# A change to a kernel

A Trainium2 kernel in raw Bass. Each change is traced through the code before it is run; then its result is given, and at the end why.

## The inputs

From the reference program:

~~~python
kernel_name = 'mk_xattn_ffn_d2_seqx_r8_1f17cd'
~~~

The reference program's inputs, by name, type and shape:

~~~text
x: float32 [8, 128, 512]
ctx_4096: float32 [8, 128, 512]
mask_1x1xSxS2_ff0: float32 [1, 1, 128, 128]
L0_xattn_Wq: float32 [512, 512]
L0_xattn_bq: float32 [512]
L0_xattn_Wk: float32 [512, 512]
L0_xattn_bk: float32 [512]
L0_ffn_W: float32 [512, 512]
L0_ffn_b: float32 [512]
L0_ffn_A: float32 [64, 512]
L0_ffn_B: float32 [512, 64]
L0_ffn_gate_w: float32 [4, 512]
L0_ffn_gate_b: float32 [4]
L1_xattn_q_proj_w: float32 [4096, 512]
L1_xattn_k_proj_w: float32 [1024, 512]
L1_xattn_v_proj_w: float32 [1024, 512]
L1_xattn_o_proj_w: float32 [512, 4096]
L1_xattn_q_norm_w: float32 [128]
L1_xattn_k_norm_w: float32 [128]
L1_ffn_gate_w: int32 [512, 1792]
L1_ffn_gate_z: int32 [4, 1792]
L1_ffn_gate_s: float32 [4, 1792]
L1_ffn_up_w: int32 [512, 1792]
L1_ffn_up_z: int32 [4, 1792]
L1_ffn_up_s: float32 [4, 1792]
L1_ffn_down_w: int32 [1792, 512]
L1_ffn_down_z: int32 [14, 512]
L1_ffn_down_s: float32 [14, 512]
~~~

## The kernel

This version passes the check below. Parts that the changes do not touch are left out, as marked.

~~~python
from contextlib import ExitStack
import concourse.bass as bass
from concourse import mybir
F32 = mybir.dt.float32
F32R = mybir.dt.float32r
I32 = mybir.dt.int32
ALU = mybir.AluOpType
ACT = mybir.ActivationFunctionType
AX_X = mybir.AxisListType.X
P = 128
T = 8
HALF = T // 2
D = 512
KT = D // P
TOK = T * P
# ... lines 16 to 36 left out
def cross_attention_ffn(nc, x, ctx, ctxT, wk0, wq0, bqk, wkey, wffn, wval, agT, bTb, gate_b, norm_w, mask,
                        wqo, ffn_w, ffn_z, ffn_s, out):
    with ExitStack() as stack:
        def sb(name, shape, dt=F32):
            return stack.enter_context(nc.sbuf_tensor(name, shape, dt))
        def sem(name):
            return stack.enter_context(nc.semaphore(name))
        resid = sb("resid", [P, T, D])
        xnT_hi = sb("xnT_hi", [P, KT, TOK], F32R)
        xnT_lo = sb("xnT_lo", [P, KT, TOK], F32R)
# ... lines 47 to 70 left out
        down_s = sb("down_s", [P, 2, KT])
# ... lines 72 to 84 left out
        scr = nc.dram_tensor("block_bounce", (2, KT, 32, KT, 2 * P), F32, kind="Internal").ap()
# ... lines 86 to 89 left out
        QUART = KT * TOK
# ... lines 91 to 96 left out
        hmT = kv[0:RMAX + 1, o + T * RMAX:o + T * RMAX + TOK]
        o += T * RMAX + TOK
# ... lines 99 to 103 left out
        GATE, UP, DOWN = (slice(k * D, (k + 1) * D) for k in range(3))
# ... lines 105 to 107 left out
        def gated(par):
            a = 4 * UW + par * TOK
            return kv[:, a:a + TOK]
        accT = kv[:, 2 * QUART:3 * QUART].rearrange("p (c n) -> p c n", c=KT)
        upped, tmp_a, tmp_b, tmp_c = (kv[:, 3 * QUART + k * TOK:3 * QUART + (k + 1) * TOK] for k in range(4))
# ... lines 113 to 115 left out
        def unit_h(par, part):
            a = (2 * par + part) * TOK
            return split[:, 2:4, :].rearrange("p b n -> p (b n)")[:, a:a + TOK]
# ... lines 119 to 154 left out
        def tile(t):
            return slice(t * P, (t + 1) * P)
# ... lines 157 to 169 left out
        pair = [stack.enter_context(nc.psum_tensor(f"pair{i}", [P, 2 * D], F32)) for i in range(4)]
        bank = [pair[i // 2][:, i % 2 * D:(i % 2 + 1) * D] for i in range(8)]
# ... lines 172 to 252 left out
        s_it = sem("item_product")
        s_tv = sem("item_taken_by_vector")
        s_ta = sem("item_taken_by_scalar")
        s_u3 = sem("up_summed_in_bank")
        s_fa = sem("first_unit_added_by_gpsimd")
        s_si = sem("silu")
        s_hm = sem("hidden")
        s_hh = sem("hidden_hi")
        s_hl = sem("hidden_lo")
        s_pa = sem("down_added_from_a")
        s_pb = sem("down_added_from_b")
        s_oc = sem("out_copied")
        s_po = sem("out_added_by_gpsimd")
        s_ot = sem("sum_transposed")
        s_out = sem("stored")
        block = stack.enter_context(nc.Block())
        def lo_done(eng, c):
            if isinstance(c, int) and c < WQ0 and c % 3:
                eng.wait_ge(s_loc, c - c // 3)
            elif isinstance(c, int) and c < WQ0:
                eng.wait_ge(s_lo, c // 3 + 1)
            elif isinstance(c, int) and c < WGRP + KT:
                eng.wait_ge(s_lo, c - WQ0 + KT + 1)
            elif isinstance(c, int) and c == WGRP + POOL_EARLY:
                eng.wait_ge(s_lo, WGRP + KT - WQ0 + KT + 1)
            elif isinstance(c, int) and c < WGRP + LATE:
                eng.wait_ge(s_elo, c - WGRP - KT + 1 - (c > WGRP + POOL_EARLY))
            else:
                eng.wait_ge(s_lo, c - WQ0 + KT + 1 - (LATE - KT - 1))
        def at(p, k):
            return k if p is None else BODY * p + k
        def unit_at(p, k):
            return k if p is None else 2 * p + k
        VALUES_AT = {-6: (11,), -5: (12,), -4: (13,), -3: (14,), -2: (15,)}
        EARLY_CHUNKS = {-5: (4, 5), -4: (6, 7), -1: (8, 9)}
        POOL_EARLY = 8
# ... lines 289 to 297 stand in the diff
        def item(n, pos):
# ... lines 299 to 305 stand in the diff
            return 12 + len(V_POS) * (n - 2) + V_POS.index(pos) + 1
        def by_scalar(n, pos):
            if isinstance(n, int) and n == 1:
                return 8 + sum(k != 3 for k in A_POS if k <= pos)
            return 11 + len(A_POS) * (n - 2) + A_POS.index(pos) + 1
        def half(h):
# ... lines 312 to 318 stand in the diff
            return gated(e // 2)[:, half(e % 2)]
        @block.sync
        def _(sp):
            def load(c, src):
                if c >= FIRST + RING:
                    lo_done(sp, c - RING)
                sp.dma_start(chunk_raw(c), src).then_inc(s_first[c] if c < FIRST else s_raw[c % RING], 16)
            for k in range(KT):
                load(3 * k, wk0[k])
                for h in range(2):
                    load(3 * k + 1 + h, ctxT[k, :, h * D:(h + 1) * D])
                if k in (1, 2):
                    half = slice(HALF * (k - 1), HALF * k)
                    sp.dma_start(resid[:, half, :], x[half].rearrange("b p d -> p b d")).then_inc(s_x[k - 1], 16)
            for dst, src in ((bias, bqk), (nw, norm_w), (mask_sb, mask), (gb, gate_b.to_broadcast([P, NR])),
                             (gds, ffn_s)):
                sp.dma_start(dst[:], src).then_inc(s_small, 16)
            for c in range(WQ0, WGRP):
                w, c0 = [(w, c0) for w, c0 in ((wq0, WQ0), (wkey, WKEY), (wffn, WFFN), (wval, WVAL))
                         if c >= c0][-1]
                load(c, w[c - c0])
                if c == WKEY - 1:
                    sp.dma_start(ctxn, ctx.rearrange("b p d -> p b d")).then_inc(s_ctxn, 16)
                if c == WFFN - 1:
                    sp.wait_ge(s_pv0, T)
                    sp.dma_start(ag_sb, agT).then_inc(s_lora, 16)
# ... lines 345 to 350 left out
            def bounce_columns(c):
                return slice(0 if c < STEPS else P, 2 * P if c >= PLAG else P)
            def bounce_write(c):
# ... lines 354 to 360 left out
                for quad in range(KT):
                    rows = slice(32 * quad, 32 * (quad + 1))
# ... lines 363 to 390 left out
            for j in range(-LEAD, STEPS - 2):
                step(j)
                if j in FIRST_UNITS:
                    par, which = FIRST_UNITS[j]
                    sp.wait_ge(s_c, T * -(-(par + 1) * 2 * UW // TOK))
# ... lines 396 to 411 left out
        def _(pool):
# ... lines 413 to 424 left out
            def ln_rstd(k, h):
                n = 2 * k + h
                first, end = LN_GROUPS[h] if k == 3 else (HALF * h, HALF * (h + 1))
                cols, size = slice(first, end), end - first
# ... lines 429 to 457 left out
            def sub(i, p, cols, done):
                n, par = unit_at(p, i), i % 2
# ... lines 460 to 469 left out
            def hidden_lo(i, p):
                n, par = unit_at(p, i), i % 2
                pool.wait_ge(s_hh, n + 1)
                pool.tensor_tensor(unit_h(par, 1), hidden, as32(unit_h(par, 0)), ALU.subtract).then_inc(s_hl, 1)
            def add_down(i, p, c):
                n = unit_at(p, i)
                if c == 0:
                    pool.wait_ge(s_ta, by_scalar(n + 1, 9))
                else:
                    pool.wait_ge(s_ta, by_scalar(n + 2, 3))
                tmp, done = (tmp_a, s_pa) if c == 0 else (tmp_b, s_pb)
                pool.tensor_tensor(accT[:, c, :], accT[:, c, :], tmp, ALU.add).then_inc(done, 1)
# ... lines 482 to 497 left out
            def step(j, p):
                def valid(k):
                    return 0 <= k and (p is not None or k < STEPS)
                if valid(j + 3):
                    i = j + 3
                    pool.wait_ge(s_ri, at(p, i) + 1)
                    pool.tensor_tensor(heads(prob[:]), heads(prob[:]), over(rinv[:, 0:REP], P), ALU.mult)\
# ... lines 505 to 552 left out
            for e, (dst, tmp, h) in enumerate((dst, tmp, h) for h in range(2)
                                              for dst, tmp in ((gated(0), tmp_a), (upped, tmp_b))):
                pool.wait_ge(s_ta, 2 * e + 2)
                pool.tensor_tensor(dst[:, half(h)], dst[:, half(h)], tmp[:, half(h)], ALU.add).then_inc(s_fa, 1)
# ... lines 557 to 563 left out
            def last_added(e, h, c):
                tmp, done = (tmp_a, s_pa) if c == 0 else (tmp_c, s_pb)
                pool.wait_ge(s_ta, by_scalar(LAST, 9) + 2 + e)
                pool.wait_ge(done, LAST - 1)
                pool.tensor_tensor(accT[:, c, half(h)], accT[:, c, half(h)], tmp[:, half(h)], ALU.add)\
                    .then_inc(done, 1)
            pool.wait_ge(s_ta, by_scalar(LAST, 9) + 1)
            pool.tensor_tensor(accT[:, 3, :], accT[:, 3, :], tmp_b, ALU.add).then_inc(s_pb, 1)
            for e, (h, c) in enumerate(((0, 0), (0, 3), (1, 0))):
                last_added(e, h, c)
            for e, t in enumerate(OUT_POOL):
# ... lines 575 to 577 left out
        def _(act):
            def hi(c):
# ... lines 580 to 584 left out
                act.activation(chunk_dst(c, 0), chunk_raw(c), ACT.Copy).then_inc(s_hi, 1)
            def ln_hi(k, t, keep=False):
# ... lines 587 to 589 left out
                if keep:
                    act.activation(xnT32[:, :, tile(t)], src, ACT.Copy)
                act.activation(xnT_hi[:, :, tile(t)], src, ACT.Copy).then_inc(s_xhi, 1)
# ... lines 593 to 598 left out
            for n in range(4 * KT):
# ... lines 600 to 602 left out
                dst = (k0T, q0T)[is_q]
                act.activation(dst[:, m, h * D:(h + 1) * D], bank[KQ_BANK[n % 6]][:], ACT.Identity,
# ... lines 605 to 614 left out
            for b in range(T):
                act.wait_ge(s_nm0, b // HALF + 1)
                act.activation(p0[:, tile(b)], bank[4 + b // HALF][:, tile(b % HALF)], ACT.Exp,
                               bias=nmax[:, b:b + 1], scale=SCALE0, accum_out=rsum[:, b:b + 1]).then_inc(s_ex0, 1)
            for h in range(2):
                act.wait_ge(s_pt0, HALF * (h + 1))
                act.activation(p0T[h][:], bank[h][:], ACT.Copy).then_inc(s_pe0, 1)
            def squares(src, par, s_done):
                for h in range(REP):
                    done = act.activation(sq[:, tile(h)], src[:, tile(h)], ACT.Square, scale=float(P) ** -0.5,
# ... lines 625 to 627 left out
            for m in range(2 * T + 2):
# ... lines 629 to 637 left out
                if m >= 2:
# ... lines 639 to 641 left out
                    act.activation(keyT.rearrange("p (g n) -> p g n", g=NKV)[:, g0:g0 + REP, tile(n % T)],
                                   heads(bank[2 + n % 2][:]), ACT.Copy, scale=wqk[:, 0:1]).then_inc(s_ke, 1)
# ... lines 644 to 649 left out
            for h in range(2):
                act.wait_ge(s_ht, HALF * (h + 1))
                act.activation(hmT[0:RMAX, h * D:(h + 1) * D], bank[4 + h][0:RMAX, :], ACT.Copy).then_inc(s_he, 1)
# ... lines 653 to 655 left out
            def copy_values(m):
                act.wait_ge(s_v, m + 1)
                vb, t = divmod(m, T)
                act.activation(val[:, t * NKV * P + vb * D:t * NKV * P + (vb + 1) * D], bank[6 + m % 2][:],
                               ACT.Copy).then_inc(s_ve1, 1)
# ... lines 661 to 666 left out
            def weight_hi(n, p):
# ... lines 668 to 676 left out
                act.activation(chunk_dst(WGRP + n, 0), raw[:, n % 2, :], ACT.Copy).then_inc(s_wh, 1)
            def step(j, p):
                def valid(k):
                    return 0 <= k and (p is not None or k < STEPS)
                if valid(j):
# ... lines 682 to 684 left out
                    act.activation(aoT_hi[:], bank[6][:], ACT.Copy).then_inc(s_ah, 1)
# ... lines 686 to 702 left out
                if valid(j + LEAD - 1):
# ... lines 704 to 707 left out
                    act.activation(by_head(headT[:]), landed(i, 0), ACT.Copy).then_inc(s_qt, 1)
                if valid(j + 2):
# ... lines 710 to 713 left out
                    act.activation(vcur_hi[:], val[:, bass.ds(g * P + (i % T) * NKV * P, P)], ACT.Copy)\
                        .then_inc(s_vh, 1)
                if p is None and j == STEPS - 3:
                    for t in range(2):
                        ln_hi(3, t)
                if valid(j + 2):
                    i = j + 2
                    act.wait_ge(s_br, 16 * (at(p, i) + PLAG + 1))
                    if p is not None or i >= 1:
                        act.wait_ge(s_e, at(p, i))
                    act.activation(by_head(probT_hi[:]), landed(i + PLAG, 1), ACT.Copy).then_inc(s_pt, 1)
                if valid(j + 4):
                    i = j + 4
                    act.wait_ge(s_mx, at(p, i) + 1)
                    if p is not None or i >= 1:
                        act.wait_ge(s_tp, at(p, i))
                    for h in range(REP):
                        done = act.activation(prob[:, tile(h)], bank[2 + i % 2][:, tile(h)], ACT.Exp,
                                              bias=nmax[:, h:h + 1], accum_out=rsum[:, h:h + 1])
                    done.then_inc(s_ex, 1)
            def ready(i, p, cols, part, done):
                act.activation(unit_w(i % 2, part), unit_raw(i % 2, 1)[:, cols].bitcast(I32), ACT.Copy).then_inc(done, 1)
            def gate_ready(i, p):
                act.wait_ge(s_sg, unit_at(p, i) + 1)
                if i < 2 and p is None:
                    act.wait_ge(s_a, STEPS - T * (1 - i))
                else:
                    act.wait_ge(s_it, 4 * KT if p is None and i == 2 else item(unit_at(p, i) - 2, 5))
                ready(i, p, GATE, 0, s_ug)
# ... lines 743 to 749 stand in the diff
                if p is not None or i >= 2:
                    act.wait_ge(s_it, item(unit_at(p, i), 3))
                ready(i, p, DOWN, 2, s_ud)
            for j in range(-LEAD, WARM):
                step(j, None)
            with act.Fori(0, STEPS // BODY - 1) as p:
                for j in range(WARM, WARM + BODY):
                    step(j, p)
            for j in range(STEPS - BODY + WARM, STEPS):
                step(j, None)
                if j == STEPS - 9:
                    gate_ready(0, None)
                if j == STEPS - 8:
                    up_ready(0, None)
                if j == STEPS - 7:
                    down_ready(0, None)
                if j == STEPS - 5:
                    gate_ready(1, None)
                if j == STEPS - 2:
                    for t in range(2, HALF):
                        ln_hi(3, t)
                if j == STEPS - 4:
                    act.wait_ge(s_ri, STEPS)
                    act.activation(rsum[:, 0:1], rsum[:, 0:1], ACT.Silu)
            def scales(i, p):
                act.activation(gu_s[:, i % 2, :], gds[:, bass.ds(unit_at(p, i), 1), 0:2 * KT], ACT.Copy)\
                    .then_inc(s_gs, 1)
            def down_scales(i, p):
                act.activation(down_s[:, i % 2, :], gds[:, bass.ds(unit_at(p, i), 1), 2 * KT:3 * KT], ACT.Copy)\
                    .then_inc(s_ds, 1)
            def first(h, which):
                src, dst, tmp = ((0, 1), gated(0), tmp_a) if which == 0 else ((6, 4) if h == 0 else (0, 4), upped, tmp_b)
                if which == 0 and h == 1:
                    src = (1, 2)
                for k in range(2):
                    act.wait_ge(s_it, 2 * KT * h + KT * which + k + 1)
                    act.activation((dst, tmp)[k][:, half(h)], bank[src[k]][:], ACT.Copy,
                                   scale=gu_s[:, 0, KT * which + k:KT * which + k + 1]).then_inc(s_ta, 1)
            def silu(i, p, cols=slice(0, TOK)):
# ... lines 789 to 795 stand in the diff
                act.activation(unit_h(par, 0), hidden, ACT.Copy).then_inc(s_hh, 1)
            def unit(i, p):
                n, par = unit_at(p, i), i % 2
                act.wait_ge(s_gs, n + 1)
                take(i, p, 0, gated(par), gu_s[:, par, 0:1])
                hidden_hi(i - 1, p)
                up_ready(i, p)
                if not skipped(i, p, 3):
                    first_sum = p is None and i == 2
                    if i == 2:
                        act.wait_ge(s_ds, 1)
                    elif p is not None or i >= 4:
                        act.wait_ge(s_pb, n - 3)
                    take(i, p, 3, accT[:, 3, :] if first_sum else tmp_b, down_s[:, par, 3:4])
                if p is not None or i >= 2:
                    act.wait_ge(s_tv, by_vector(n, 1))
                down_ready(i, p)
                act.wait_ge(s_ta, by_scalar(n, 0 if skipped(i, p, 3) else 3))
                down_scales(i, p)
                if p is not None or i < LAST:
                    scales(i + 1, p)
                take(i, p, 6, upped, gu_s[:, par, KT:KT + 1])
                act.wait_ge(s_tv, by_vector(n, 5))
                silu(i, p)
                if p is not None or i < LAST:
                    gate_ready(i + 1, p)
                act.wait_ge(s_ds, n)
# ... lines 823 to 826 left out
                take(i, p, 9, accT[:, 0, :] if p is None and i == 1 else tmp_a, down_s[:, 1 - par, 0:1])
# ... lines 828 to 830 left out
            first(0, 0)
            for t in range(HALF, HALF + 2):
                ln_hi(3, t)
            for t in range(HALF + 2, T):
                ln_hi(3, t)
            first(0, 1)
            down_scales(0, None)
            scales(1, None)
            act.wait_ge(s_tv, 2)
            silu(0, None, half(0))
            first(1, 0)
            first(1, 1)
            act.wait_ge(s_tv, 5)
            silu(0, None, half(1))
            for i in range(1, 4):
                unit(i, None)
            with act.Fori(0, UNITS // 2 - 3) as p:
                for u in range(2):
                    unit(u + 4, p)
            for i in range(UNITS - 2, UNITS):
                unit(i, None)
            def last_hi(h):
                act.wait_ge(s_hm, UNITS + 1 + h)
                act.activation(unit_h(LAST % 2, 0)[:, half(h)], hidden[:, half(h)], ACT.Copy).then_inc(s_hh, 1)
            last_hi(0)
            take(LAST, None, 9, tmp_a, down_s[:, 1 - LAST % 2, 0:1])
# ... lines 857 to 863 stand in the diff
                if e == 0:
                    act.wait_ge(s_pa, LAST - 1)
                act.activation((tmp_a if c == 0 else tmp_c)[:, half(h)], bank[last_bank(c, h)][:], ACT.Copy,
                               scale=down_s[:, LAST % 2, c:c + 1]).then_inc(s_ta, 1)
            for e, t in enumerate(OUT_POOL):
                act.wait_ge(s_ot, t + 1)
                act.activation(out_tmp(e), bank[out_bank(t)][:], ACT.Copy).then_inc(s_oc, 1)
        @block.vector
        def _(dve):
            def ln_tile_stats(t):
                dve.bn_stats(st[:, t, :], resid[:, t, :]).then_inc(s_st, 1)
            def ln_stats(k, h, first=None, end=None, done=0):
                first, end = HALF * h if first is None else first, HALF * (h + 1) if end is None else end
                for t in range(first + done, end):
                    ln_tile_stats(t)
                ln_aggr(k, first, end)
            def ln_aggr(k, first, end):
                for t in range(first, end):
                    dve.wait_ge(s_st, T * k + t + 1)
                    dve.bn_aggr(mv[:, t, :], st[:, t, :]).then_inc(s_ag, 1)
            def ln_norm(k, t):
                n = T * k + t
                group = [h for h, (first, _) in enumerate(LN_GROUPS) if t >= first][-1] if k == 3 else t // HALF
                dve.wait_ge(s_rstd, 2 * k + group + 1)
                if n >= 2 and k != 3:
                    dve.wait_ge(s_xt, n - 1)
                dve.tensor_scalar(ln_buf(k, t), resid[:, t, :], mv[:, t, 0:1], rstd[:, t:t + 1],
                                  ALU.subtract, ALU.mult).then_inc(s_xn, 1)
# ... lines 892 to 910 left out
            dve.tensor_tensor(wqk[:], nw[:, 0:1], nw[:, 1:2], ALU.mult).then_inc(s_wqk, 1)
# ... lines 912 to 915 left out
            for h in range(2):
                cols = slice(HALF * h, HALF * (h + 1))
# ... lines 918 to 920 left out
                dve.tensor_scalar(nmax[:, cols], rinv[:, cols], -SCALE0, None, ALU.mult).then_inc(s_nm0, 1)
            dve.wait_ge(s_nm0, 2)
            for h in range(2):
                cols = slice(HALF * h, HALF * (h + 1))
                dve.wait_ge(s_ex0, HALF * (h + 1))
                dve.reciprocal(rinv[:, cols], rsum[:, cols]).then_inc(s_ri0, 1)
            def key_norm(n):
# ... lines 928 to 932 left out
                dve.tensor_tensor(heads(norm[:, n % 2, :]), heads(bank[6 + n % 2][:]), over(rms[:, n % 2, :], P),
                                  ALU.mult).then_inc(s_kn, 1)
            for b in range(T):
# ... lines 936 to 939 left out
                dve.scalar_tensor_tensor(out=resid[:, b, :], in0=bank[PV_BANK[b % 4]][:], scalar=rinv[:, b:b + 1],
                                         in1=resid[:, b, :], op0=ALU.mult, op1=ALU.add).then_inc(s_at0, 1)
# ... lines 942 to 958 left out
            for h in range(2):
                cols = slice(HALF * h, HALF * (h + 1))
# ... lines 961 to 974 left out
            for r in range(1, NR):
                rows = slice(RANKS[r - 1], RANKS[r])
                dve.tensor_tensor(hs[:, :, rows], hs[:, :, rows],
                                  ind[:, :, r - 1:r].to_broadcast([P, T, RANKS[r] - RANKS[r - 1]]), ALU.mult)\
# ... lines 979 to 997 left out
            def step(j, p):
# ... lines 999 to 1021 left out
                if valid(j + 4):
# ... lines 1023 to 1026 left out
                    for h in range(REP):
                        cur = bank[2 + i % 2][:, tile(h)]
                        done = dve.scalar_tensor_tensor(out=cur, in0=cur, scalar=rms[:, i % 4, h:h + 1],
                                                        in1=mask_sb[:], op0=ALU.mult, op1=ALU.add)
# ... lines 1031 to 1035 left out
                        .then_inc(s_mx, 1)
            for j in range(-LEAD, WARM):
                step(j, None)
                for n in EARLY_CHUNKS.get(j, ()):
                    if n != POOL_EARLY:
                        early_lo(n)
            with dve.Fori(0, STEPS // BODY - 1) as p:
                for j in range(WARM, WARM + BODY):
                    step(j, p)
            for j in range(STEPS - BODY + WARM, STEPS):
                if j == STEPS - 3:
                    for t in range(HALF):
                        ln_norm(3, t)
                if j == STEPS - 1:
                    for t in range(HALF, HALF + 2):
                        ln_norm(3, t)
                step(j, None)
                if j >= STEPS - 7:
                    dve.wait_ge(s_add, T + j)
                    ln_tile_stats(j - STEPS + 7)
                if j == STEPS - 4:
                    ln_aggr(3, 0, HALF)
                if j == STEPS - 3:
                    for t in range(2):
                        ln_lo(3, t)
                if j == STEPS - 2:
                    ln_aggr(3, HALF, HALF + 2)
# ... lines 1063 to 1069 stand in the diff
                done.then_inc(s_u3 if in_place else s_tv, 1)
            def take_down(i, p, pos, c, first):
                n = unit_at(p, i)
                owner = n - (1 if pos > 4 else 2)
                scale = down_s[:, (i - (1 if pos > 4 else 2)) % 2, c:c + 1]
# ... lines 1075 to 1081 stand in the diff
                dve.tensor_tensor(hidden[:, cols], src, gated(i % 2)[:, cols], ALU.mult).then_inc(s_hm, 1)
            def unit(i, p):
                n, par = unit_at(p, i), i % 2
                g = gated(par)
                def scale(k):
                    return gu_s[:, par, k:k + 1]
                dve.wait_ge(s_gs, n + 1)
                if not skipped(i, p, 1):
                    take_down(i, p, 1, 2, p is None and i == 2)
                for pos, k in ((2, 1), (4, 2), (5, 3)):
                    if k == 1:
                        dve.wait_ge(s_ta, by_scalar(n, 0))
                    else:
                        dve.wait_ge(s_tv, by_vector(n, 2 if k == 2 else 4))
                    take(i, p, pos, g, scale(k), g)
                for pos, k in ((7, 1), (8, 2)):
                    if k == 1:
                        dve.wait_ge(s_ta, by_scalar(n, 6))
                    else:
                        dve.wait_ge(s_tv, by_vector(n, 7))
                    take(i, p, pos, upped, scale(KT + k), upped)
# ... lines 1103 to 1114 stand in the diff
                cur = bank[src][:]
                done = dve.scalar_tensor_tensor(out=cur if in_place else dst[:, half(h)], in0=cur,
                                                scalar=gu_s[:, 0, KT * which + k:KT * which + k + 1],
                                                in1=dst[:, half(h)], op0=ALU.mult, op1=ALU.add)
                done.then_inc(s_u3 if in_place else s_tv, 1)
            ln_aggr(3, T - 2, T - 1)
            ln_norm(3, T - 2)
            add_out(STEPS - 1, None)
            dve.wait_ge(s_add, T + STEPS)
            ln_stats(3, 1, first=T - 1)
            ln_lo(3, HALF)
            ln_lo(3, HALF + 1)
            ln_norm(3, T - 1)
            for t in range(HALF + 2, T):
                ln_lo(3, t)
            g0 = gated(0)
            dve.wait_ge(s_gs, 1)
            for h in range(2):
                dve.wait_ge(s_fa, 2 * h + 1)
                first_take(h, 2, (2, 3)[h], g0)
                dve.wait_ge(s_tv, 3 * h + 1)
                first_take(h, 3, (3, 7)[h], g0)
                dve.wait_ge(s_fa, 2 * h + 2)
                first_take(h, 2, 5, upped)
                dve.wait_ge(s_tv, 3 * h + 3)
                first_take(h, 3, 6, upped, in_place=True)
                dve.wait_ge(s_u3, h + 1)
                dve.wait_ge(s_si, h + 1)
                times_silu(0, half(h), bank[6][:], None)
            for i in range(1, 4):
                unit(i, None)
            with dve.Fori(0, UNITS // 2 - 3) as p:
                for u in range(2):
                    unit(u + 4, p)
# ... lines 1149 to 1157 stand in the diff
                dve.wait_ge(s_u3, UNITS + 1 + h)
                dve.wait_ge(s_si, UNITS + 1)
                times_silu(LAST, half(h), cur, None)
            def last_lo(h):
                dve.wait_ge(s_hh, UNITS + h)
                dve.tensor_tensor(unit_h(LAST % 2, 1)[:, half(h)], hidden[:, half(h)],
                                  as32(unit_h(LAST % 2, 0)[:, half(h)]), ALU.subtract).then_inc(s_hl, 1)
# ... lines 1165 to 1179 stand in the diff
                dve.scalar_tensor_tensor(out=dst, in0=bank[last_bank(c, h)][:], scalar=down_s[:, LAST % 2, c:c + 1],
                                         in1=dst, op0=ALU.mult, op1=ALU.add).then_inc(s_tv, 1)
            for t in range(T):
                if t not in OUT_POOL:
                    dve.wait_ge(s_ot, t + 1)
                    dve.tensor_tensor(resid[:, t, :], bank[out_bank(t)][:], resid[:, t, :], ALU.add)\
                        .then_inc(s_add, 1)
        @block.tensor
        def _(pe):
            def three(dst, l_hi, l_lo, r_hi, r_lo, first, last):
                pe.matmul(dst, l_hi, r_hi, start=first, stop=False)
                pe.matmul(dst, l_hi, r_lo, start=False, stop=False)
                return pe.matmul(dst, l_lo, r_hi, start=False, stop=last)
            def ln_transpose(k, t):
                n = T * k + t
                pe.wait_ge(s_xn, n + 1)
                if k == 3 and t == T - 2:
                    pe.wait_ge(s_add, T + STEPS)
                elif k == 3 and t == T - 1:
                    pe.wait_ge(s_ta, 1)
                elif k == 3 and t >= HALF:
                    pe.wait_ge(s_xlo, n - 3)
                elif n >= 2 and not (k == 3 and t < HALF):
                    pe.wait_ge(s_xlo, n - 1)
                for m in range(KT):
                    done = pe.transpose(ln_bank(k, t)[:, tile(m)], ln_buf(k, t)[:, tile(m)], ident[:])
                done.then_inc(s_xt, 1)
# ... lines 1207 to 1314 left out
                if t == 0:
                    lo_done(pe, WVAL + KT * (vb + 1) - 1)
                if m >= 2:
                    pe.wait_ge(s_ve1, m - 1)
                for k in range(KT):
                    done = three(bank[6 + m % 2][:], ctxT_tile(t, 0, k), ctxT_tile(t, 1, k),
                                 wbuf(1 - vb, 0)[:, k, :], wbuf(1 - vb, 1)[:, k, :], k == 0, k == KT - 1)
                done.then_inc(s_v, 1)
            for m in range(T + 3):
                values(m)
                if 2 <= m < T + 2:
                    ln_transpose(2, m - 2)
            pe.wait_ge(s_add, T)
            def product(dst, w, r_hi, r_lo):
                pe.matmul(dst, w, r_hi, start=True, stop=False)
                return pe.matmul(dst, w, r_lo, start=False, stop=True)
            def first(h, which, k, b):
                product(bank[b][:], unit_w(0, which)[:, tile(k)], xnT_hi[:, k, half(h)], xnT_lo[:, k, half(h)])\
                    .then_inc(s_it, 1)
            def both(i, p, q, kind, k):
                par = i % 2
                for h in range(2):
                    if kind in "GU":
                        w, r_hi, r_lo = unit_w(par, 0 if kind == "G" else 1), xnT_hi[:, k, half(h)], xnT_lo[:, k, half(h)]
                    else:
                        w, r_hi, r_lo = unit_w(par, 2), unit_h(par, 0)[:, half(h)], unit_h(par, 1)[:, half(h)]
# ... lines 1341 to 1347 stand in the diff
                else:
# ... lines 1349 to 1374 stand in the diff
                        pe.wait_ge(s_uu, n + 1)
# ... lines 1376 to 1382 stand in the diff
                if p is None and j == -2:
                    values(VALUES_AT[j][0])
                if valid(j + LEAD):
                    i = j + LEAD
                    n, t = at(p, i), i % T
                    if t == 0:
                        lo_done(pe, WGRP + n + KT - 1)
                    if i == T and p is None:
                        lo_done(pe, WGRP + LATE - 1)
                    if i < T and p is None:
                        pe.wait_ge(s_xlo, 2 * T + t + 1)
                    if p is not None or i >= 2:
                        pe.wait_ge(s_sq, n - 1)
                        pe.wait_ge(s_tq, n - 1)
                    b = WQ_BUF[i // T % 2]
                    for k in range(KT):
                        done = three(bank[i % 2][:], xnT_hi[:, k, tile(t)], xnT_lo[:, k, tile(t)],
                                     wbuf(b, 0)[:, k, :], wbuf(b, 1)[:, k, :], k == 0, k == KT - 1)
                    done.then_inc(s_a, 1)
                for m in VALUES_AT.get(j, ()) if p is None and j < -2 else ():
                    values(m)
                if valid(j + 4):
                    i = j + 4
                    n, t = at(p, i), i % T
                    g = i // T if p is None else 2 * p + i // T
                    pe.wait_ge(s_qt, n + 1)
                    if p is not None or i >= 2:
                        pe.wait_ge(s_ex, n - 1)
                    for h in range(REP):
                        done = pe.matmul(bank[2 + i % 2][:, tile(h)], headT[:, tile(h)],
                                         keyT[:, bass.ds(g * TOK + t * P, P)], start=True, stop=True)
# ... lines 1414 to 1465 left out
                pe.wait_ge(s_xlo, 3 * T + HALF + k)
                first(0, 1, k, 3 + k)
            ln_transpose(3, T - 1)
            pe.wait_ge(s_ta, 3)
            first(0, 1, 3, 6)
            pe.wait_ge(s_xlo, 4 * T)
            for k, b in enumerate((1, 2, 3, 7)):
                if k == 0:
                    pe.wait_ge(s_ta, 2)
                if k in (1, 2):
                    pe.wait_ge(s_tv, k)
                first(1, 0, k, b)
            for k, b in enumerate((0, 4, 5, 6)):
                if k == 1:
                    pe.wait_ge(s_ta, 4)
                if k == 2:
                    pe.wait_ge(s_tv, 3)
                if k == 3:
                    pe.wait_ge(s_hm, 1)
                first(1, 1, k, b)
            for i in range(1, 4):
                unit(i, None)
            with pe.Fori(0, UNITS // 2 - 3) as p:
                for u in range(2):
                    unit(u + 4, p)
            for i in range(UNITS - 2, UNITS):
# ... lines 1492 to 1498 stand in the diff
                    if h == 0:
                        if c == 0:
# ... lines 1501 to 1509 stand in the diff
                            unit_h(LAST % 2, 0)[:, half(h)], unit_h(LAST % 2, 1)[:, half(h)]).then_inc(s_it, 1)
# ... lines 1511 to 1517 stand in the diff
                    done = pe.transpose(bank[out_bank(t)][:, tile(c)], accT[:, c, tile(t)], ident[:])
                done.then_inc(s_ot, 1)
def _program(nc, shapes):
    args = {n: nc.dram_tensor(f"in_{n}_dram", s, d, kind="ExternalInput").ap() for n, s, d in shapes}
    args["out"] = nc.dram_tensor("out_0_dram", (T, P, D), F32, kind="ExternalOutput").ap()
    cross_attention_ffn(nc, **args)
def kernel(**inputs):
    import numpy as np
    import concourse.bacc as bacc
    from concourse.bass_utils import run_bass_kernel_spmd
    a = {k: np.asarray(v) for k, v in inputs.items()}
    def rows(w):
        return w.T
    def blocks(w, n):
        return w.reshape(-1, P, w.shape[1] // n, n).transpose(2, 0, 1, 3)
    def units(w):
        return w.reshape(KT, P, UNITS, P).transpose(2, 1, 0, 3).reshape(UNITS, P, D)
    def unit_rows(w):
        return w.reshape(KT, UNITS, P).transpose(1, 0, 2).reshape(UNITS, D)
    laid = {
        "x": a["x"],
        "ctx": a["ctx_4096"],
        "ctxT": a["ctx_4096"].reshape(TOK, D).T.reshape(KT, P, TOK),
        "wk0": rows(a["L0_xattn_Wk"]).reshape(KT, P, D),
        "wq0": rows(a["L0_xattn_Wq"]).reshape(KT, P, D),
        "bqk": np.concatenate([a["L0_xattn_bq"].reshape(KT, P).T, a["L0_xattn_bk"].reshape(KT, P).T], 1),
# ... lines 1544 to 1567 left out
~~~

## The check

Each version is built for the chip and then run in the instruction-level simulator with its race detector on. The run must end, and the outputs must be finite and agree with the reference within bounds. A version can fail by a data race, a semaphore race, a deadlock, NaN or inf, wrong values, a read of memory that it has not written, or a refusal by the build. The simulator fills memory that was never written with NaN and refuses most reads of bytes that still belong to an earlier tile.

## Change 1, to the kernel above

~~~diff
--- before.py
+++ after.py
@@ -289,9 +289,26 @@
         CHUNKS_LOADED = {-5: (6, 7), -4: (8, 9)}
         FIRST_UNITS = {30: (0, 0), 33: (0, 1), 50: (1, 0), 52: (1, 1)}
         ORDER = (("G", 0), ("E", 2), ("G", 1), ("E", 3), ("G", 2), ("G", 3),
-                 ("U", 0), ("U", 1), ("U", 2), ("D", 0), ("U", 3), ("D", 1))
+                 ("U", 0), ("U", 1), ("U", 2), ("D", 0), ("D", 1), ("U", 3))
         ITEMS = len(ORDER)
         LAST = UNITS - 1
+        SUM, SIDE = ITEMS - 1, ITEMS - 2
+        FIRST_PAIRS = (0, None, 2, None, 1, 0, 2, 3, 1, 0, 2, 3)
+        PAIRS = ((1, 0, 2, 1, 3, 0, 2, 1, 3, 0, 2, 1), (3, 0, 2, 3, 1, 0, 2, 3, 1, 0, 2, 3))
+        def order(i, p):
+            return ORDER[:SIDE] + (ORDER[SUM], ORDER[SIDE]) if p is None and i == LAST else ORDER
+        def pair_of(i, p, pos):
+            if p is None and i == 1:
+                return FIRST_PAIRS[pos]
+            return PAIRS[i % 2][pos if pos < ITEMS else 8 + pos % 4]
+        def holder(i, p, pos):
+            q = pair_of(i, p, pos)
+            for back in range(pos - 1, -1, -1):
+                if not skipped(i, p, back) and pair_of(i, p, back) == q:
+                    return i, back
+            for back in range(ITEMS - 1, -1, -1):
+                if not skipped(i - 1, p, back) and pair_of(i - 1, p, back) == q:
+                    return i - 1, back
         OUT_POOL = (1, 3, 5)
         def skipped(i, p, pos):
             return p is None and i == 1 and ORDER[pos][0] == "E"
@@ -299,7 +316,7 @@
             if isinstance(n, int) and n == 1:
                 return 4 * KT + sum(ORDER[k][0] != "E" for k in range(pos + 1))
             return 6 * KT + 2 + ITEMS * (n - 2) + pos + 1
-        V_POS, A_POS = (1, 2, 4, 5, 7, 8, 11), (0, 3, 6, 9)
+        V_POS, A_POS = (1, 2, 4, 5, 7, 8, SIDE), (0, 3, 6, 9)
         def by_vector(n, pos):
             if isinstance(n, int) and n == 1:
                 return 6 + sum(k != 1 for k in V_POS if k <= pos)
@@ -312,7 +329,7 @@
             return slice(h * D, (h + 1) * D)
         LAST_DOWN = (0, 3, 1, 2)
         def last_bank(c, h):
-            return 2 * ((14 + LAST_DOWN.index(c)) % 4) + h
+            return 2 * pair_of(LAST, None, ITEMS + 2 + LAST_DOWN.index(c)) + h
         def out_bank(t):
             return 2 * (t % HALF) + t // HALF
         def out_tmp(e):
@@ -743,7 +760,7 @@
             def up_ready(i, p):
                 act.wait_ge(s_su, unit_at(p, i) + 1)
                 if p is not None or i >= 2:
-                    act.wait_ge(s_it, 4 * KT if p is None and i == 2 else item(unit_at(p, i) - 2, 10))
+                    act.wait_ge(s_it, 4 * KT if p is None and i == 2 else item(unit_at(p, i) - 2, SUM))
                 ready(i, p, UP, 1, s_uu)
             def down_ready(i, p):
                 act.wait_ge(s_sd, unit_at(p, i) + 1)
@@ -789,7 +806,7 @@
                 act.activation(gated(i % 2)[:, cols], gated(i % 2)[:, cols], ACT.Silu).then_inc(s_si, 1)
             def take(i, p, pos, dst, scale):
                 act.wait_ge(s_it, item(unit_at(p, i), pos))
-                act.activation(dst, pair[pos % 4][:], ACT.Copy, scale=scale).then_inc(s_ta, 1)
+                act.activation(dst, pair[pair_of(i, p, pos)][:], ACT.Copy, scale=scale).then_inc(s_ta, 1)
             def hidden_hi(i, p):
                 n, par = unit_at(p, i), i % 2
                 act.wait_ge(s_hm, n + 2)
@@ -857,7 +874,7 @@
             last_hi(1)
             act.wait_ge(s_pb, LAST - 2)
             act.wait_ge(s_it, item(LAST, 13))
-            act.activation(tmp_b, pair[13 % 4][:], ACT.Copy, scale=down_s[:, 1 - LAST % 2, 3:4]).then_inc(s_ta, 1)
+            act.activation(tmp_b, pair[pair_of(LAST, None, 13)][:], ACT.Copy, scale=down_s[:, 1 - LAST % 2, 3:4]).then_inc(s_ta, 1)
             act.wait_ge(s_ds, UNITS)
             for e, (h, c) in enumerate(((0, 0), (0, 3), (1, 0))):
                 act.wait_ge(s_it, item(LAST, 13) + KT * h + LAST_DOWN.index(c) + 1)
@@ -1063,7 +1080,7 @@
                     for t in range(2, HALF):
                         ln_lo(3, t)
             def take(i, p, pos, dst, scale, acc, in_place=False):
-                cur = pair[pos % 4][:]
+                cur = pair[pair_of(i, p, pos)][:]
                 dve.wait_ge(s_it, item(unit_at(p, i), pos))
                 done = dve.scalar_tensor_tensor(out=cur if in_place else dst, in0=cur, scalar=scale, in1=acc,
                                                 op0=ALU.mult, op1=ALU.add)
@@ -1075,7 +1092,7 @@
                 dve.wait_ge(s_ds, owner + 1)
                 if first:
                     dve.wait_ge(s_it, item(n, pos))
-                    dve.tensor_scalar(accT[:, c, :], pair[pos % 4][:], scale, None, ALU.mult).then_inc(s_tv, 1)
+                    dve.tensor_scalar(accT[:, c, :], pair[pair_of(i, p, pos)][:], scale, None, ALU.mult).then_inc(s_tv, 1)
                 else:
                     take(i, p, pos, accT[:, c, :], scale, accT[:, c, :])
             def times_silu(i, cols, src, done):
@@ -1103,12 +1120,12 @@
                 dve.wait_ge(s_tv, by_vector(n, 8))
                 if p is None and i == LAST:
                     return
-                take(i, p, 10, None, scale(KT + 3), upped, in_place=True)
+                take_down(i, p, SIDE, 1, p is None and i == 1)
+                take(i, p, SUM, None, scale(KT + 3), upped, in_place=True)
                 dve.wait_ge(s_u3, n + 2)
                 dve.wait_ge(s_si, n + 2)
                 dve.wait_ge(s_hl, n)
-                times_silu(i, slice(0, TOK), pair[10 % 4][:], None)
-                take_down(i, p, 11, 1, p is None and i == 1)
+                times_silu(i, slice(0, TOK), pair[pair_of(i, p, SUM)][:], None)
             def first_take(h, k, src, dst, in_place=False):
                 which = 0 if dst is not upped else 1
                 dve.wait_ge(s_it, 2 * KT * h + KT * which + k + 1)
@@ -1149,9 +1166,9 @@
             for i in range(UNITS - 2, UNITS):
                 unit(i, None)
             def last_sum(h):
-                cur = bank[2 * (10 % 4) + h][:]
+                cur = bank[2 * pair_of(LAST, None, SIDE) + h][:]
                 if h == 0:
-                    dve.wait_ge(s_it, item(LAST, 10))
+                    dve.wait_ge(s_it, item(LAST, SIDE))
                     dve.wait_ge(s_hl, LAST)
                 dve.scalar_tensor_tensor(out=cur, in0=cur, scalar=gu_s[:, LAST % 2, 2 * KT - 1:2 * KT],
                                          in1=upped[:, half(h)], op0=ALU.mult, op1=ALU.add).then_inc(s_u3, 1)
@@ -1165,15 +1182,15 @@
             last_sum(0)
             last_sum(1)
             last_lo(0)
-            take_down(LAST, None, 11, 1, False)
+            take_down(LAST, None, SUM, 1, False)
             last_lo(1)
             dve.wait_ge(s_it, item(LAST, 12))
-            dve.scalar_tensor_tensor(out=accT[:, 2, :], in0=pair[12 % 4][:], scalar=down_s[:, 1 - LAST % 2, 2:3],
+            dve.scalar_tensor_tensor(out=accT[:, 2, :], in0=pair[pair_of(LAST, None, 12)][:], scalar=down_s[:, 1 - LAST % 2, 2:3],
                                      in1=accT[:, 2, :], op0=ALU.mult, op1=ALU.add).then_inc(s_tv, 1)
             dve.wait_ge(s_ds, UNITS)
             for h, c in ((0, 1), (0, 2), (1, 3), (1, 1), (1, 2)):
                 dve.wait_ge(s_it, item(LAST, 13) + KT * h + LAST_DOWN.index(c) + 1)
-                dve.wait_ge(s_tv, by_vector(LAST, 11) + 1)
+                dve.wait_ge(s_tv, by_vector(LAST, SIDE) + 1)
                 if c == 3:
                     dve.wait_ge(s_pb, LAST - 1)
                 dst = accT[:, c, half(h)]
@@ -1341,7 +1358,7 @@
                     done = product(bank[2 * q + h][:], w[:, tile(k)], r_hi, r_lo)
                 done.then_inc(s_it, 1)
             def taken(i, p, pos):
-                if pos == 10:
+                if pos == SUM:
                     pe.wait_ge(s_hm, unit_at(p, i) + 2)
                 elif pos in V_POS:
                     pe.wait_ge(s_tv, by_vector(unit_at(p, i), pos))
@@ -1349,26 +1366,22 @@
                     pe.wait_ge(s_ta, by_scalar(unit_at(p, i), pos))
             def unit(i, p):
                 n = unit_at(p, i)
-                for pos, (kind, k) in enumerate(ORDER):
+                for pos, (kind, k) in enumerate(order(i, p)):
                     if skipped(i, p, pos):
                         continue
-                    if p is None and i == 1 and pos < 6:
+                    if p is None and i == 1 and pos in (0, 2, 4, 7):
                         if pos == 0:
                             pe.wait_ge(s_ta, 7)
                         if pos == 2:
                             pe.wait_ge(s_ta, 8)
                             pe.wait_ge(s_tv, 6)
                         if pos == 4:
-                            pe.wait_ge(s_ta, by_scalar(1, 0))
-                        if pos == 5:
                             pe.wait_ge(s_tv, 4)
-                    elif p is None and i == 1 and pos == 7:
-                        pe.wait_ge(s_tv, 5)
-                        pe.wait_ge(s_hm, 2)
-                    elif pos >= 4:
-                        taken(i, p, pos - 4)
-                    elif not (p is None and i == 2 and pos in (1, 3) and skipped(1, None, pos)) or True:
-                        taken(i - 1, p, pos + 8)
+                        if pos == 7:
+                            pe.wait_ge(s_tv, 5)
+                            pe.wait_ge(s_hm, 2)
+                    else:
+                        taken(holder(i, p, pos)[0], p, holder(i, p, pos)[1])
                     if pos == 0:
                         pe.wait_ge(s_ug, n + 1)
                     if pos == 6:
@@ -1376,7 +1389,7 @@
                     if kind == "D" and k == 0:
                         pe.wait_ge(s_ud, n)
                         pe.wait_ge(s_hl, n)
-                    both(i - {"G": 0, "U": 0, "D": 1, "E": 2}[kind], p, pos % 4, kind, k)
+                    both(i - {"G": 0, "U": 0, "D": 1, "E": 2}[kind], p, pair_of(i, p, pos), kind, k)
             def step(j, p):
                 def valid(k):
                     return 0 <= k and (p is not None or k < STEPS)
@@ -1492,7 +1505,7 @@
                 unit(i, None)
             for pos, k in ((12, 2), (13, 3)):
                 taken(LAST, None, pos - 4)
-                both(LAST - 1, None, pos % 4, "E", k)
+                both(LAST - 1, None, pair_of(LAST, None, pos), "E", k)
             for h in range(2):
                 pe.wait_ge(s_hl, LAST + 1 + h)
                 for c in LAST_DOWN:
@@ -1501,9 +1514,9 @@
                             pe.wait_ge(s_ud, UNITS)
                             pe.wait_ge(s_hm, UNITS + 2)
                         elif c == 3:
-                            pe.wait_ge(s_tv, by_vector(LAST, 11))
+                            pe.wait_ge(s_tv, by_vector(LAST, SIDE))
                         elif c == 1:
-                            pe.wait_ge(s_tv, by_vector(LAST, 11) + 1)
+                            pe.wait_ge(s_tv, by_vector(LAST, SIDE) + 1)
                         else:
                             pe.wait_ge(s_ta, by_scalar(LAST, 9) + 1)
                     product(bank[last_bank(c, h)][:], unit_w(LAST % 2, 2)[:, tile(c)],
@@ -1511,7 +1524,7 @@
             for t in range(T):
                 if t % HALF == 0:
                     h = t // HALF
-                    pe.wait_ge(s_tv, by_vector(LAST, 11) + 1 + (2, 5)[h])
+                    pe.wait_ge(s_tv, by_vector(LAST, SIDE) + 1 + (2, 5)[h])
                     pe.wait_ge(s_pa, LAST + h)
                     pe.wait_ge(s_pb, LAST)
                 for c in range(KT):
~~~

### Trace

1. Hunks in diff order.
 - Helpers: `ORDER` swaps its last two entries, so D1 is at 10 and U3 at 11. `SUM` = 11 and `SIDE` = 10. `PAIRS`, `FIRST_PAIRS`, `order`, `pair_of` and `holder` are new.
 - `V_POS` ends in `SIDE`. `last_bank` uses `pair_of`. `up_ready` waits for `item(n-2, SUM)`.
 - Scalar and vector `take`, `take_down` and the tail reads take their PSUM pair from `pair_of`.
 - Vector `unit`: D1 is taken before the in-place sum and `times_silu`.
 - Vector tail: `last_sum` uses `SIDE` and `take_down(LAST, None, SUM, ...)`.
 - PE: `taken`, `unit`, items 12 and 13, the last downs and the output transposes.

2. Counts. `item(1, pos)` skips two E entries, so positions 0, 2, 4..11 give 17..26. From n = 2 it is 26 + 12(n-2) + pos + 1. `by_vector(1, ...)` gives 7, 8, 9, 10, 11, 12 for 2, 4, 5, 7, 8, 10. The vector queue in unit 1 increments `s_tv` for exactly those takes in that order, and the sum increments `s_u3`. From n = 2, seven increments per unit match `len(V_POS)`. `by_scalar` is untouched. The counts agree.

3. Unit 1 inherits banks from unit 0.
 - Does pos 0 in pair 0 (banks 0, 1) wait enough? Scalar `first` leaves bank 1 at `s_ta` 5 and bank 0 at 7. The wait is 7, which is enough.
 - Pos 2, pair 2 (banks 4, 5): scalar bank 4 at `s_ta` 8, vector bank 5 at `s_tv` 6. Both are waited.
 - Pos 4 has moved to pair 1 (banks 2, 3): bank 2 was freed at `s_ta` 6, already passed; bank 3 by the h=1 G2 take at `s_tv` 4. `pe.wait_ge(s_tv, 4)` stands there.
 - Pos 7, pair 3 (banks 6, 7): bank 7 at `s_tv` 5; bank 6 holds the in-place sum read by `times_silu`, and `s_hm` 2 covers it.

4. Rest of unit 1 through `holder`: pos 5 (pair 0) finds 0 and waits `by_scalar(1,0)` = 9; pos 6 (pair 2) finds 2; pos 8 (pair 1) finds 4; pos 9 (pair 0) finds 5; pos 10 (pair 2) finds 6; pos 11 (pair 3) finds 7. The `None` entries are skipped. The final holders are pair 0: 9, pair 1: 8, pair 2: 10, pair 3: 11.

5. Even unit after an odd one, for example 2 or 4. Row (1,0,2,1,3,0,2,1,3,0,2,1). Pos 0 finds previous 8, pos 1 previous 9, pos 2 previous 10, pos 3 own 0, pos 4 (pair 3) previous 11, then 5 to 1, 6 to 2, 7 to 3, 8 to 4, 9 to 5, 10 to 6, 11 to 7. Pos 4 reaches `if pos == SUM` and waits `s_hm` at (n-1)+2. For unit 2 that is 3: two from unit 0 and one from unit 1. This wait covers the in-place write and the read by `times_silu`.

6. Odd unit after even: pair 1 holds the sum, pair 3 holds position 8. Pos 0 (pair 3) finds previous 8, pos 4 (pair 1) finds previous 11. The other chains mirror step 5. In the Fori body u=0 gives i=4 with holder i-1=3, so `unit_at(p, 3)` = 2p+3, the real predecessor. Units from UNITS-2 are traced with p None and the same parity. Every holder's wait names the engine that reads it, which keeps bank collisions out, as the Trainium skill's PSUM page demands.

7. The old PE wait on `s_hm` fell at pos 2 and now falls at pos 4. Did anything lean on it? Pos 1 and 3 are E products of hidden n-2. Those `unit_h` bytes are rewritten by `hidden_hi(n)` only after `s_hm` of unit n, which needs U3 at pos 11. Their lo part was awaited at the previous unit's D0 (`pe.wait_ge(s_hl, n)`). Down weights are rewritten after `item(n, 3)`. Nothing is exposed.

8. Weight buffer for U: U3 now ends at 11, and `up_ready` waits `item(n-2, SUM)`. For unit 3 that is item(1,11) = 26, U3 of unit 1. LAST's swapped order is never anyone's n-2. Closed by that line.

9. Vector reorder. The DVE page says the per-op DRAIN does not make a same-engine read-after-write safe. The SUM take reads `upped` from take 8, awaited by `by_vector(n, 8)` before D1. `times_silu` reads the pair after `s_u3` n+2. D1 reads `accT[:, 1, :]` written one unit earlier at `by_vector(n-1,10)`; the waits for `by_vector(n,2)` and later dominate it. `hidden` is overwritten after `s_hl` n. `down_s` for D1 has parity (i-1), guarded by `s_ds` n, and its rewrite in the next unit follows `by_vector(n+1,1)`, which is later than D1. `gu_s` and `upped` are rewritten by scalar after `hidden_hi`, hence after `s_hm`, which is still after SUM.

10. Deadlock? The sum of n needs D1 of n first. D1 needs `s_hl` n: scalar `take` 0 of n, `hidden_hi(n-1)`, then pool. None needs `s_hm` of n. PE pos 4 of n+1 waits `s_hm` n, which needs silu n; scalar issues that in unit n after take 6 and `s_tv` at 5. Scalar take 0 of n+1 needs only PE pos 0, which waits vector take 8 of n. No cycle appears among the printed waits.

11. LAST (odd): `order` puts U3 at 10 in pair 2 and D1 at 11 in pair 3. Vector `unit` returns after the wait for 8. `last_sum` reads banks 4+h after `item(LAST, 10)`. `take_down(LAST, None, SUM, 1)` waits item 11 and reads pair 3, owner n-1. Its `s_tv` is the seventh, `by_vector(LAST, SIDE)`.

12. Items 12 and 13: pair index 8 and 9, so pairs 1 and 0. `taken(LAST, None, pos - 4)` waits 8 (pair 1, vector) and 9 (pair 0, scalar). Readers use the same `pair_of`.

13. Last downs: `pair_of` 14..17 gives pairs 2, 3, 1, 0 for c = 0, 3, 1, 2. c=0 waits `s_hm` UNITS+2, covering pair 2's sums; c=3 waits D1's take; c=1 waits one more, the E2 take from pair 1; c=2 waits `by_scalar(LAST,9) + 1`, the E3 take from pair 0. c=1 and c=2 have exchanged pairs against the old code, and the waits fit the new assignment.

14. Output transposes touch bank 2(t%4)+h. For h=0, base+1+2 covers vector reads of (0,1) and (0,2), while `s_pa` LAST and `s_pb` LAST cover the scalar copies. For h=1, base+1+5 and `s_pa` LAST+1 cover the rest. Good.

15. Lines 823 to 826 and 460 to 469 are left out; an old literal such as `by_vector(.., 11)` there cannot be excluded by reading. Printed users of these positions are all converted. New operands are the same kinds as before, with one PSUM tensor input per vector instruction.

16. Weighing: no fault found. The riskiest new access is G2 at pos 4 overwriting the pair that carried the previous sum; `pe.wait_ge(s_hm, unit_at(p, i) + 2)` through `holder` closes it. The forecast is a pass.

Verdict before the run: it passes the check (chance of passing: 92 in 100).

### Result

The version passed the check. It also gave the right result on a Trainium2 chip.

## Why change 1 passed

A near version failed with a data race:

~~~text
PsumBankConflict: PSUM bank conflict (core 0): DVE READ(pair3) and the earlier PE WRITE(pair3) both use PSUM bank 6, partitions 0-31, and nothing orders them: the earlier instruction is PE instruction #3590 and engine DVE is only synchronized with PE instructions through #3588.
Prior Instruction I-8422 :  PE Matmult out=[dt.float32@pair3_set:[[1024, 128], [1, 512]]] in=[dt.float32r@split_set+9216:[[16384, 128], [1, 512]], dt.float32r@split_set+5248:[[16384, 128], [1, 128]]] start_tensor_calc=False stop_tensor_calc=True tile_size=(128, 128) tile_position=(0, 0) 
[cut]
~~~

From that version to this one:

~~~diff
--- before.py
+++ after.py
@@ -1167,5 +1167,5 @@
                 unit(i, None)
             def last_sum(h):
-                cur = bank[2 * pair_of(LAST, None, SUM) + h][:]
+                cur = bank[2 * pair_of(LAST, None, SIDE) + h][:]
                 if h == 0:
                     dve.wait_ge(s_it, item(LAST, SIDE))
~~~

The tail is the easiest place to break. For `LAST`, `order` swaps the final two products, so U3 is issued at position 10 and D1 at 11. `pair_of` still goes by position: `PAIRS[1][10]` is 2 and `PAIRS[1][11]` is 3. U3 therefore sits in pair 2 (banks 4 and 5) and D1 in pair 3 (banks 6 and 7). `last_sum` waits for `item(LAST, SIDE)`, which covers the products through position 10 and not the one at 11, and `cur = bank[2 * pair_of(LAST, None, SIDE) + h][:]` reads the bank of the product at position 10.

The near version kept that wait but read `pair_of(LAST, None, SUM)`, pair 3, which D1's matmuls may still be writing. The message names exactly this: a DVE read of `pair3`, bank 6, with DVE synchronized through PE #3588 while the writer is #3590. The message also bears out that the writer is D1: its moving operand lies in `split_set`, where `unit_h` lives, while a U product would read `xnT_hi` or `xnT_lo`, and in `LAST` position 11 is the next product after the one that was awaited. The rule that two engines must be kept apart per bank and quadrant is in the Trainium skill's PSUM page and in the message. The near version was not run on a chip.

In the units, apart from the literal waits of unit 1 at positions 0, 2, 4 and 7, `holder` makes PE wait for the pair's last reader, and where that reader is the sum, `taken` waits for `s_hm`.

The trace in hindsight. The forecast was right. Step 11 decided it: it put U3 in pair 2, D1 in pair 3 and had `last_sum` read banks 4+h. It took `LAST` as odd, which no printed line states; the near run's `pair3` agrees, since an even `LAST` would give `PAIRS[0][11]` = 1.

Step 10 is false in "needs only PE pos 0": scalar take 0 also follows `act.wait_ge(s_gs, n + 1)`. That wait is met by scalar's own earlier `scales`, so no cycle follows.

Step 15 left lines 823 to 826 and 460 to 469 open; the pass shows that they cause no failure in the check. Step 16 ranked the G2 overwrite as riskiest, while the near failure lay in the tail that step 11 had already closed.

To carry over. When a reorder swaps two products only in the last unit, check for each tail reader that the wait's position and the position that selects its PSUM pair name the same product.
